# A change to a kernel

A Trainium2 kernel in raw Bass for eight cores. Each change is traced through the code before it is run; then its result is given, and at the end why.

## The inputs

From the reference program:

~~~python
kernel_name = 'mk_adj_preln_d2_adj_r2_20bb8a'
~~~

The reference program's inputs, by name, type and shape, before any split over the cores:

~~~text
x: float32 [8, 1024, 128]
adj: float32 [1024, 1024]
L0_gnn_Ws: float32 [3, 128, 128]
L0_gnn_bias: float32 [128]
L1_gnn_weight_1: float32 [128, 128, 7]
~~~

## The kernel

This version passes the check below. Parts that the changes do not touch are left out, as marked.

~~~python
from contextlib import ExitStack
import concourse.bass as bass
from concourse import mybir
F32 = mybir.dt.float32
F16 = mybir.dt.float16
BF16 = mybir.dt.bfloat16
I32 = mybir.dt.int32
ALU = mybir.AluOpType
ACT = mybir.ActivationFunctionType
AX = mybir.AxisListType
CORES = 8
P = 128
EXPONENT = 0x7F800000
ONE_ULP = 1 << 23
BIAS = 127
LEAST_DEGREE = 2.0 ** -45
PART_LOG = 14
PART = 2.0 ** PART_LOG
H_SCALE = 2.0 ** 11
ROW_ROOT = 32.5
EPS = 1e-5
SCALE_FIELD = 189
BATCHES = ((0, 1), (2,), (3,), (4,), (5,), (6,), (7,), (8,))
def build(nc, x, adj_t, w0, bias, w1, out):
    _, M, F = x.shape
    N = M * P
    HALF = N // 2
    Q = M // 2
    with ExitStack() as ctx:
        def sb(name, shape, dt=F32):
            return ctx.enter_context(nc.sbuf_tensor(name, shape, dt))
        def sem(name):
            return ctx.enter_context(nc.semaphore(name))
        A32 = sb("A32", [P, M, M, P])
        ATh = sb("ATh", [P, M, M, P], F16)
        ATl = sb("ATl", [P, M, M, P], F16)
        AZh = sb("AZh", [P, M, P], F16)
        AZl = sb("AZl", [P, M, P], F16)
        x_in = sb("x_in", [P, M, F])
        xb = sb("xb", [P, M, F])
        xn = sb("xn", [P, M, F])
        x2 = sb("x2", [P, M, F])
        R0 = sb("R0", [P, M, F])
        G = sb("G", [P, M, F])
        HW = sb("HW", [P, M, 2, F])
        HV = sb("HV", [P, M, 4, F])
        XV = sb("XV", [P, M, F])
        R = sb("R", [P, M, F])
# ... lines 49 to 54 left out
        wcat = [sb("w0_in", [P, 3, F]), sb("w1_in", [P, 7, F])]
        NB = [3, 4]
# ... lines 57 to 70 left out
        gmax = sb("gmax", [P, M + 1])
        gmax_bf = gmax[:, :].bitcast(BF16).rearrange("p (m h) -> p m h", h=2)
        gpow, scale, back = (sb(n, [P, M + 1]) for n in "gpow scale back".split())
        root_in, root, positive, rinv0, rinv, d0, d1, d2, dp, dinv, drho, dr2 = (
            sb(n, [P, M]) for n in "root_in root positive rinv0 rinv d0 d1 d2 dp dinv drho dr2".split())
        zw0, zrow1, alpha0, alpha1, ev2, ev3, ev4 = (
            sb(n, [P, M]) for n in "zw0 zrow1 alpha0 alpha1 ev2 ev3 ev4".split())
        squares = sb("squares", [P, 5])
# ... lines 79 to 82 left out
        wscale1, wback1, k0, c1k, dk = (
            sb(n, [P, 1]) for n in "wscale1 wback1 k0 c1k dk".split())
        c0, c0inv, c1, c1inv, c2, c2inv, c3, c3inv, c4, c4inv, grow, growp, growi, q2, q2p, q2i = (
            sb(n, [P, 1]) for n in
            "c0 c0inv c1 c1inv c2 c2inv c3 c3inv c4 c4inv grow growp growi q2 q2p q2i".split())
        def bank(name):
            return ctx.enter_context(nc.psum_tensor(name, [P, 512], F32))
        psY = [bank("psY0"), bank("psY1")]
        psT = [bank("psT0"), bank("psT1")]
        psW = [bank(f"psW{i}") for i in range(4)]
        Y_BANKS = (psY[0], psY[1], psW[0], psW[1], psW[2], psW[3], psT[0], psT[1])
        HW_BANKS = Y_BANKS[Q:]
        deg_ps = psY[0][:, 0:M]
        total_ps = psY[1][:, 0:M + 1]
        f_ps = psY[1][:, M + 1:M + 2]
        x_landed = [sem(f"x_landed{a}") for a in range(2)]
        adj_landed = [sem(f"adj_landed{k}") for k in range(M)]
        (w0_landed, w1_landed, bias_landed, out_landed, consts, ident_made, dve_step, w0_ready, w1_ready,
         gram, gram_max, total, scaled, at_hi, at_lo, at_lo_last, zd_hi, zd_lo,
         ln_var, ln_sd, ln_shift, xn_act, xn_pool, xn_dve, xT_done, hT_hi, hT_lo,
         w_hi, w_lo, w1_scaled, g_done, hw_done, hw_copied, g_copied, degrees, root_in_ready, root_ready, f_col, f_sum, z_scale,
         b_squares, b_roots, b_cols, b_row_ps, b_row, b_bc_ps, b_bound_read,
         z_hi, z_lo, y_done, r_made, r0_done, xb_done, x2_done, hv_ps, hv_copied, xv_made,
         result_made) = (sem(n) for n in """w0_landed w1_landed bias_landed out_landed consts ident_made dve_step w0_ready
         w1_ready gram gram_max total scaled at_hi at_lo at_lo_last zd_hi zd_lo
         ln_var ln_sd ln_shift xn_act xn_pool xn_dve xT_done hT_hi hT_lo
         w_hi w_lo w1_scaled g_done hw_done hw_copied g_copied degrees root_in_ready root_ready f_col f_sum z_scale
         b_squares b_roots b_cols b_row_ps b_row b_bc_ps b_bound_read
         z_hi z_lo y_done r_made r0_done xb_done x2_done hv_ps hv_copied xv_made result_made""".split())
        def half(a):
            return slice(a * HALF, (a + 1) * HALF)
        def node_tile(t):
            return slice(t * P, (t + 1) * P)
        def tiles(a):
            return range(a * Q, (a + 1) * Q)
        def in_bank(t):
            return slice((t % Q) * F, (t % Q + 1) * F)
        def g_tile(t):
            return psW[t // Q][:, in_bank(t)]
        def y_tile(p, t):
            if p == 2:
                return Y_BANKS[Q + t // 2][:, t % 2 * F:(t % 2 + 1) * F]
            return Y_BANKS[t][:, 0:F]
        def slot(r):
            return r + 1
        def batch_of(r):
            return [i for i, b in enumerate(BATCHES) if slot(r) in b][0]
        def y_count(p, t):
            return p * M + t + 1
        def z_ready(p, k):
            return p * M + k + 1
        def r_count(p, t):
            return {0: 0, 2: M, 3: 2 * M}[p] + t + 1
        def upper_half(ap):
            return ap.bitcast(BF16).rearrange("p (i h) -> p i h", h=2)[:, :, 1]
        block = ctx.enter_context(nc.Block())
        @block.sync
        def _(sp):
            def load_block(r):
                sp.dma_start(A32[:, r, :, :].rearrange("p k i -> p (k i)"), adj_t[r]).then_inc(adj_landed[r], 16)
            sp.dma_start(x_in[:, 0:Q, :], x[:, 0:Q, :]).then_inc(x_landed[0], 16)
            sp.dma_start(wcat[0][:, :, :], w0).then_inc(w0_landed, 16)
            sp.dma_start(x_in[:, Q:M, :], x[:, Q:M, :]).then_inc(x_landed[1], 16)
            for r in range(M):
                load_block(r)
            sp.dma_start(wcat[1][:, :, :], w1).then_inc(w1_landed, 16)
            sp.dma_start(bias_b[:, :], bias.partition_broadcast(P)).then_inc(bias_landed, 16)
            for t in range(M):
                sp.wait_ge(result_made, t + 1)
                sp.dma_start(out[t], result[:, t, :]).then_inc(out_landed, 16)
            sp.wait_ge(out_landed, 16 * M)
        @block.gpsimd
        def _(pool):
            nc.gpsimd.memset(ident[:, :], 0.0).then_inc(ident_made, 1)
            pool.wait_ge(ident_made, 1)
            nc.gpsimd.affine_select(out=ident[:, :], in_=ident[:, :], compare_op=ALU.not_equal, fill=1.0, base=0,
                                    pattern=[[-1, P]], channel_multiplier=1).then_inc(ident_made, 1)
            def zero_diagonal(out_ap, in_ap, done):
                nc.gpsimd.affine_select(out=out_ap, in_=in_ap, compare_op=ALU.not_equal, fill=0.0, base=0,
                                        pattern=[[-1, P]], channel_multiplier=1).then_inc(done, 1)
            def zero_hi(r):
                pool.wait_ge(at_hi, r + 1)
                zero_diagonal(AZh[:, r, :], ATh[:, r, r, :], zd_hi)
            def zero_lo(r):
                if r == M - 1:
                    pool.wait_ge(at_lo_last, 1)
                else:
                    pool.wait_ge(at_lo, r + 1)
                zero_diagonal(AZl[:, r, :], ATl[:, r, r, :], zd_lo)
            pool.wait_ge(w0_landed, 16)
            nc.gpsimd.tensor_tensor(wcat[0][:, 1, :], wcat[0][:, 1, :], wcat[0][:, 0, :], ALU.subtract).then_inc(w0_ready, 1)
            pool.wait_ge(w0_ready, 1)
            nc.gpsimd.tensor_scalar(wcat[0][:, 0, :], wcat[0][:, 0, :], 2.0, 1.0, ALU.mult, ALU.mult).then_inc(w0_ready, 1)
            pool.wait_ge(ln_shift, 1)
            for t in tiles(1):
                nc.gpsimd.tensor_scalar(xn[:, t, :], x_in[:, t, :], rstd[:, t:t + 1], shift[:, t:t + 1],
                                        ALU.mult, ALU.add).then_inc(xn_pool, 1)
            for r in range(M):
                zero_hi(r)
                zero_lo(r)
            pool.wait_ge(z_scale, 1)
            pool.wait_ge(w1_landed, 16)
            nc.gpsimd.tensor_tensor(wcat[1][:, 0:3, :], wcat[1][:, 0:3, :], wcat[1][:, 4:7, :], ALU.add).then_inc(w1_ready, 1)
            pool.wait_ge(bias_landed, 16)
            for a in range(2):
                pool.wait_ge(x_landed[a], 16)
                nc.gpsimd.tensor_tensor(xb[:, a * Q:(a + 1) * Q, :], x_in[:, a * Q:(a + 1) * Q, :],
                                        bias_b[:, :].unsqueeze(1).broadcast_to([P, Q, F]), ALU.add).then_inc(xb_done, 1)
            for a in range(2):
                pool.wait_ge(hw_copied, 2 * (a + 1))
# ... lines 193 to 195 left out
            for a in range(2):
                pool.wait_ge(ln_shift, 2 + a)
                t = tiles(a)[3]
                nc.gpsimd.tensor_scalar(xn[:, t, :], x2[:, t, :], rstd[:, t:t + 1], shift[:, t:t + 1],
                                        ALU.mult, ALU.add).then_inc(xn_pool, 1)
            for t in range(M):
                pool.wait_ge(x2_done, t + 1)
# ... lines 203 to 205 left out
        def _(act):
            def deviation(call, s):
                act.wait_ge(ln_var, call + 1)
                nc.scalar.activation(sd[:, s], var[:, s], ACT.Sqrt).then_inc(ln_sd, 1)
            def normalise(call, src, ts):
                act.wait_ge(ln_shift, call + 1)
                for t in ts:
                    nc.scalar.activation(xn[:, t, :], src[:, t, :], ACT.Identity, scale=rstd[:, t:t + 1],
                                         bias=shift[:, t:t + 1]).then_inc(xn_act, 1)
            def adjacency_hi(r):
                act.wait_ge(adj_landed[r], 16)
                act.wait_ge(scaled, batch_of(r) + 1)
                nc.scalar.activation(ATh[:, r, :, :], A32[:, r, :, :], ACT.Copy,
                                     scale=scale[:, slot(r):slot(r) + 1]).then_inc(at_hi, 1)
            def transposed(call, ps):
                act.wait_ge(xT_done, call + 1)
                nc.scalar.activation(hT[:, half(call)], ps[:, :], ACT.Relu, scale=1 / H_SCALE).then_inc(hT_hi, 1)
            def transposed_hi(call, ps):
                act.wait_ge(xT_done, call + 1)
                nc.scalar.activation(hTh[:, half(call % 2)], ps[:, :], ACT.Relu).then_inc(hT_hi, 1)
            def weights_hi():
                act.wait_ge(w1_scaled, 1)
                act.wait_ge(w1_ready, 1)
                nc.scalar.activation(Wh[:, :], wcat[1][:, 0:NB[1], :].rearrange("p k o -> p (k o)"), ACT.Copy,
                                     scale=wscale1[:, :]).then_inc(w_hi, 1)
            def split_hi(p, k, src, s):
                nc.scalar.activation(Zh[p % 2][:, k, :], src, ACT.Copy, scale=s).then_inc(z_hi, 1)
            def hw_to_sbuf(i):
                act.wait_ge(hw_done, i + 1)
                ps = HW_BANKS[i][:, :].rearrange("p (t w f) -> p t w f", t=2, w=2)
                nc.scalar.activation(HW[:, 2 * i:2 * i + 2, :, :], ps, ACT.Copy).then_inc(hw_copied, 1)
            def hv_to_sbuf(t):
                act.wait_ge(hv_ps, t + 1)
                nc.scalar.activation(HV[:, t, :, :].rearrange("p v f -> p (v f)"), psY[t % 2][:, :], ACT.Copy,
                                     scale=wback1[:, :]).then_inc(hv_copied, 1)
            act.wait_ge(consts, 5)
            nc.scalar.activation(first_root[:, :], seed[:, :], ACT.Sqrt)
            act.wait_ge(ident_made, 2)
            nc.scalar.activation(ident_bf[:, :], ident[:, :], ACT.Copy).then_inc(ident_made, 1)
            deviation(0, slice(0, M))
            normalise(0, x_in, tiles(0))
            adjacency_hi(0)
            transposed(0, psW[2])
            adjacency_hi(1)
            transposed(1, psW[3])
            for r in range(2, M):
                adjacency_hi(r)
            for a in range(2):
                act.wait_ge(g_done, (a + 1) * Q)
                nc.scalar.activation(G[:, a * Q:(a + 1) * Q, :].rearrange("p t f -> p (t f)"), psW[a][:, :],
                                     ACT.Copy).then_inc(g_copied, 1)
            act.wait_ge(root_in_ready, 1)
            nc.scalar.activation(root[:, :], root_in[:, :], ACT.Sqrt).then_inc(root_ready, 1)
            act.wait_ge(z_scale, 1)
            for k in range(M):
                act.wait_ge(g_copied, k // Q + 1)
                split_hi(0, k, G[:, k, :], zw0[:, k:k + 1])
            for i in range(Q):
                hw_to_sbuf(i)
            act.wait_ge(b_squares, 1)
            nc.scalar.activation(bcols[:, :], squares[:, :], ACT.Sqrt).then_inc(b_roots, 1)
            act.wait_ge(z_scale, 2)
            for t in range(M):
# ... lines 269 to 271 left out
            deviation(1, slice(0, Q))
            normalise(1, x2, tiles(0)[:1])
            transposed_hi(2, psW[0])
            act.wait_ge(z_scale, 3)
            hv_to_sbuf(0)
# ... lines 277 to 294 left out
        def _(pe):
            def norm_transposes(call, ps):
                for t in tiles(call % 2):
                    last = nc.tensor.transpose(ps[:, in_bank(t)], xn[:, t, :], ident[:, :])
                last.then_inc(xT_done, 1)
            def gram_of(blocks, ps):
                for i, b in enumerate(blocks):
                    last = nc.tensor.matmul(ps, upper_half(b), upper_half(b), start=(i == 0), stop=(i == len(blocks) - 1))
                return last
            def gram_bank(s):
                b = [i for i, batch in enumerate(BATCHES) if s in batch][0]
                i = BATCHES[b].index(s)
                return psT[b % 2][:, i * P:(i + 1) * P]
            def adjacency_gram(r):
                pe.wait_ge(adj_landed[r], 16)
                gram_of([A32[:, r, k, :] for k in range(M)], gram_bank(slot(r))).then_inc(gram, 1)
            def batch_total(b):
                pe.wait_ge(gram_max, b + 1)
                if b > 0:
                    pe.wait_ge(scaled, b)
                s = slice(BATCHES[b][0], BATCHES[b][-1] + 1)
                nc.tensor.matmul(total_ps[:, s], ones_bf[:, :], gmax_bf[:, s, 1], start=True, stop=True).then_inc(total, 1)
            def state_weights(out_ps, t, blocks):
                pe.wait_ge(hT_hi, t // Q + 1)
                return nc.tensor.matmul(out_ps, hT[:, node_tile(t)], wcat[0][:, blocks, :].rearrange("p k o -> p (k o)"),
                                        start=True, stop=True)
            def split_degrees(r):
                pe.wait_ge(at_hi, r + 1)
                pe.wait_ge(at_lo, r + 1)
                others = [k for k in range(M) if k != r]
                for part in (ATh, ATl):
                    for k in others:
                        nc.tensor.matmul(deg_ps[:, r:r + 1], part[:, r, k, :], ones_16[:, :],
                                         start=(part is ATh and k == others[0]), stop=False)
                pe.wait_ge(zd_hi, r + 1)
                nc.tensor.matmul(deg_ps[:, r:r + 1], AZh[:, r, :], ones_16[:, :], start=False, stop=False)
                pe.wait_ge(zd_lo, r + 1)
                nc.tensor.matmul(deg_ps[:, r:r + 1], AZl[:, r, :], ones_16[:, :], start=False, stop=True).then_inc(degrees, 1)
            def keep_clock_up(ps, n):
                for _ in range(n):
                    nc.tensor.matmul(ps[:, :], ident_bf[:, :], idle_src[:, :], start=True, stop=True)
            def first_products(t):
                state_weights(g_tile(t), t, slice(0, 1)).then_inc(g_done, 1)
            def second_products(i):
                for t in (2 * i, 2 * i + 1):
                    last = state_weights(HW_BANKS[i][:, t % 2 * 2 * F:(t % 2 + 1) * 2 * F], t, slice(1, 3))
                last.then_inc(hw_done, 1)
            def adjacency(p, t, k):
                if p < 2 and k == t:
                    return AZh[:, t, :], AZl[:, t, :]
                return ATh[:, t, k, :], ATl[:, t, k, :]
# ... lines 346 to 386 left out
            def hv_products(t):
                if t >= 2:
                    pe.wait_ge(hv_copied, t - 1)
                pe.wait_ge(w_lo, 1)
                pe.wait_ge(hT_lo, t // Q + 1)
                h, l, ps = hTh[:, node_tile(t)], hTl[:, node_tile(t)], psY[t % 2][:, :]
                nc.tensor.matmul(ps, h, Wh[:, :], start=True, stop=False)
                nc.tensor.matmul(ps, h, Wl[:, :], start=False, stop=False)
                nc.tensor.matmul(ps, l, Wh[:, :], start=False, stop=True).then_inc(hv_ps, 1)
            def column_of_product(k):
                for t in range(M):
                    product(2, t, [k])
            pe.wait_ge(ident_made, 3)
            pe.wait_ge(consts, 5)
            def gram_and_total(r, ps, fill):
                adjacency_gram(r)
                keep_clock_up(ps, fill)
                batch_total(r)
            keep_clock_up(psT[1], 2)
            pe.wait_ge(w0_ready, 2)
            gram_of([wcat[0][:, i, :] for i in range(NB[0])], gram_bank(0)).then_inc(gram, 1)
            keep_clock_up(psT[1], 2)
            gram_and_total(0, psT[1], 1)
            gram_and_total(1, psT[0], 1)
            pe.wait_ge(xn_act, Q)
            norm_transposes(0, psW[2])
            gram_and_total(2, psT[1], 1)
            pe.wait_ge(xn_pool, Q)
            norm_transposes(1, psW[3])
            adjacency_gram(3)
            split_degrees(0)
            batch_total(3)
            adjacency_gram(4)
            split_degrees(1)
            batch_total(4)
            adjacency_gram(5)
            keep_clock_up(psT[0], 1)
            split_degrees(2)
            batch_total(5)
            for t in tiles(0):
                first_products(t)
            adjacency_gram(6)
            split_degrees(3)
            batch_total(6)
            adjacency_gram(7)
            keep_clock_up(psT[0], 1)
            batch_total(7)
            split_degrees(4)
            for t in tiles(1):
                first_products(t)
            split_degrees(5)
            second_products(0)
            split_degrees(6)
            second_products(1)
            split_degrees(7)
            second_products(2)
            pe.wait_ge(f_col, 1)
            nc.tensor.matmul(f_ps, ones_bf[:, :], squares_bf[:, 1:2, 1], start=True, stop=True).then_inc(f_sum, 1)
            second_products(3)
            for k in range(M):
                for t in (0, 1):
# ... lines 448 to 452 left out
            pe.wait_ge(w1_ready, 1)
            gram_of([wcat[1][:, i, :] for i in range(NB[1])], psY[0][:, 0:P]).then_inc(gram, 1)
            product(0, 4, range(Q, M))
            product(0, 5, range(M))
# ... lines 457 to 470 left out
            product(1, M - 2, range(Q))
            pe.wait_ge(xn_act, Q + 1)
            pe.wait_ge(xn_dve, 1)
            pe.wait_ge(xn_pool, Q + 1)
            norm_transposes(2, psW[0])
            product(1, M - 2, range(Q, M))
# ... lines 477 to 481 left out
            hv_products(3)
            pe.wait_ge(xn_act, Q + 2)
            pe.wait_ge(xn_dve, 2)
            pe.wait_ge(xn_pool, Q + 2)
            norm_transposes(3, psW[1])
            column_of_product(1)
# ... lines 488 to 503 left out
        def _(dve):
            steps = [0]
            def step(instruction):
                instruction.then_inc(dve_step, 1)
                steps[0] += 1
                return steps[0]
            def tile_statistics(t, src, made=0):
                if made:
                    dve.wait_ge(x2_done, made)
                return step(nc.vector.bn_stats(bn6[:, t, :], src[:, t, :]))
            def norm_variance(ts, statistics):
                for t, n in zip(ts, statistics):
                    dve.wait_ge(dve_step, n)
                    last = nc.vector.bn_aggr(moments[:, t, :], bn6[:, t, :])
                dve.wait_ge(dve_step, step(last))
                s = slice(ts[0], ts[-1] + 1)
                nc.vector.tensor_scalar(var[:, s], moments[:, s, 1], EPS, None, ALU.add).then_inc(ln_var, 1)
            def norm_factors(call, s):
                dve.wait_ge(ln_sd, call + 1)
                n = step(nc.vector.reciprocal(r0[:, s], sd[:, s]))
                dve.wait_ge(dve_step, n)
                n = step(nc.vector.tensor_tensor(nt[:, s], r0[:, s], var[:, s], ALU.mult))
                dve.wait_ge(dve_step, n)
                n = step(nc.vector.scalar_tensor_tensor(nt2[:, s], nt[:, s], -0.5 * H_SCALE, r0[:, s], ALU.mult, ALU.mult))
                dve.wait_ge(dve_step, n)
                n = step(nc.vector.scalar_tensor_tensor(rstd[:, s], nt2[:, s], 1.5 * H_SCALE, r0[:, s], ALU.add, ALU.mult))
                dve.wait_ge(dve_step, n)
                nc.vector.scalar_tensor_tensor(shift[:, s], moments[:, s, 0], -1.0, rstd[:, s], ALU.mult,
                                               ALU.mult).then_inc(ln_shift, 1)
            def normalise(src, ts):
                for t in ts:
                    last = nc.vector.tensor_scalar(xn[:, t, :], src[:, t, :], moments[:, t, 0:1], rstd[:, t:t + 1],
                                                   ALU.subtract, ALU.mult)
                last.then_inc(xn_dve, 1)
            def transposed_lo(call, ps):
                h = half(call % 2)
                dve.wait_ge(hT_hi, call + 1)
                nc.vector.scalar_tensor_tensor(hTl[:, h], ps[:, :], 0.0, hTh[:, h], ALU.max, ALU.subtract).then_inc(hT_lo, 1)
            def power_of_two(out_ap, in_ap):
                return step(nc.vector.tensor_scalar(out_ap.bitcast(I32), in_ap.bitcast(I32), EXPONENT, None, ALU.bitwise_and))
            def half_exponent(out_ap, in_ap):
                return step(nc.vector.tensor_scalar(out_ap.bitcast(I32), in_ap.bitcast(I32), 1, EXPONENT,
                                                    ALU.logical_shift_right, ALU.bitwise_and))
            def inverse_power(out_ap, pow_ap, log):
                return nc.vector.tensor_scalar(out_ap.bitcast(I32), pow_ap.bitcast(I32), -1.0,
                                               float((2 * BIAS + log) * ONE_ULP), ALU.mult, ALU.add)
            def inverse_root(out_ap, half_ap, log):
                return nc.vector.tensor_scalar(out_ap.bitcast(I32), half_ap.bitcast(I32), -1.0,
                                               float((SCALE_FIELD + log) * ONE_ULP), ALU.mult, ALU.add)
            def batch_maximum(b):
                dve.wait_ge(gram, sum(len(batch) for batch in BATCHES[:b + 1]))
                n = len(BATCHES[b])
                s = slice(BATCHES[b][0], BATCHES[b][-1] + 1)
                nc.vector.tensor_reduce(gmax[:, s], psT[b % 2][:, 0:n * P].rearrange("p (m i) -> p m i", m=n), AX.X,
                                        ALU.max).then_inc(gram_max, 1)
            def batch_scale(b):
                dve.wait_ge(total, b + 1)
                s = slice(BATCHES[b][0], BATCHES[b][-1] + 1)
                n = half_exponent(gpow[:, s], total_ps[:, s])
                dve.wait_ge(dve_step, n)
                inverse_root(scale[:, s], gpow[:, s], PART_LOG).then_inc(scaled, 1)
                return n
            def adjacency_lo(r):
                dve.wait_ge(at_hi, r + 1)
                ks = slice(0, M)
                if r == M - 1:
                    nc.vector.scalar_tensor_tensor(ATl[:, r, r, :], A32[:, r, r, :], scale[:, slot(r):slot(r) + 1],
                                                   ATh[:, r, r, :], ALU.mult, ALU.subtract).then_inc(at_lo_last, 1)
                    ks = slice(0, M - 1)
                nc.vector.scalar_tensor_tensor(ATl[:, r, ks, :], A32[:, r, ks, :], scale[:, slot(r):slot(r) + 1],
                                               ATh[:, r, ks, :], ALU.mult, ALU.subtract).then_inc(at_lo, 1)
            def weights_lo():
                dve.wait_ge(w_hi, 1)
                nc.vector.scalar_tensor_tensor(Wl[:, :], wcat[1][:, 0:NB[1], :].rearrange("p k o -> p (k o)"), wscale1[:, :],
                                               Wh[:, :], ALU.mult, ALU.subtract).then_inc(w_lo, 1)
            def split_lo(p, k, src, s):
                nc.vector.scalar_tensor_tensor(Zl[p % 2][:, k, :], src, s, Zh[p % 2][:, k, :], ALU.mult,
                                               ALU.subtract).then_inc(z_lo, 1)
            nc.vector.memset(seed[:, :], 1.0).then_inc(consts, 1)
            nc.vector.memset(ones_bf[:, :], 1.0).then_inc(consts, 1)
            nc.vector.memset(ones_16[:, :], 1.0).then_inc(consts, 1)
            nc.vector.memset(ones_rows_bf[:, :], 1.0).then_inc(consts, 1)
            nc.vector.memset(idle_src[:, :], 0.0).then_inc(consts, 1)
            dve.wait_ge(x_landed[0], 16)
            statistics = [tile_statistics(t, x_in) for t in tiles(0)]
            dve.wait_ge(x_landed[1], 16)
            statistics += [tile_statistics(t, x_in) for t in tiles(1)]
            norm_variance(range(M), statistics)
            norm_factors(0, slice(0, M))
            batch_maximum(0)
            batch_scale(0)
            batch_maximum(1)
            batch_scale(1)
            adjacency_lo(0)
            batch_maximum(2)
            batch_scale(2)
            adjacency_lo(1)
            batch_maximum(3)
            batch_maximum(4)
            batch_scale(3)
            adjacency_lo(2)
            batch_scale(4)
            batch_maximum(5)
            adjacency_lo(3)
            batch_scale(5)
            batch_maximum(6)
            adjacency_lo(4)
            batch_scale(6)
            batch_maximum(7)
            adjacency_lo(5)
            dve.wait_ge(dve_step, batch_scale(7))
            n_back = step(nc.vector.tensor_scalar(back[:, :].bitcast(I32), gpow[:, :].bitcast(I32),
                                                  float((2 * BIAS - SCALE_FIELD - PART_LOG) * ONE_ULP), None, ALU.add))
            nc.vector.tensor_scalar(k0[:, :], scale[:, 0:1], 1 / 4, 2.0 ** 40, ALU.mult, ALU.min)
            adjacency_lo(6)
            adjacency_lo(7)
            dve.wait_ge(degrees, M)
            dve.wait_ge(dve_step, n_back)
            nc.vector.scalar_tensor_tensor(root_in[:, :], deg_ps, LEAST_DEGREE, back[:, 1:M + 1], ALU.max,
                                           ALU.mult).then_inc(root_in_ready, 1)
            n_pos = step(nc.vector.tensor_scalar(positive[:, :], deg_ps, 0.0, None, ALU.is_gt))
            dve.wait_ge(root_in_ready, 1)
            n = step(nc.vector.reciprocal(rinv0[:, :], root_in[:, :]))
            dve.wait_ge(dve_step, n)
            n_rinv = step(nc.vector.tensor_tensor(rinv[:, :], rinv0[:, :], positive[:, :], ALU.mult))
            dve.wait_ge(dve_step, n_rinv)
            nc.vector.tensor_reduce(squares[:, 1:2], rinv[:, :], AX.X, ALU.max).then_inc(f_col, 1)
            dve.wait_ge(root_ready, 1)
            n = step(nc.vector.reciprocal(d0[:, :], root[:, :]))
            dve.wait_ge(dve_step, n)
            n = step(nc.vector.tensor_tensor(d1[:, :], d0[:, :], root_in[:, :], ALU.mult))
            n_dp = step(nc.vector.tensor_tensor(dp[:, :], d0[:, :], positive[:, :], ALU.mult))
            dve.wait_ge(dve_step, n)
            n = step(nc.vector.scalar_tensor_tensor(d2[:, :], d1[:, :], -0.5, d0[:, :], ALU.mult, ALU.mult))
            dve.wait_ge(f_sum, 1)
            n_f = half_exponent(fpow[:, :], f_ps)
            dve.wait_ge(dve_step, n)
            n_d = step(nc.vector.scalar_tensor_tensor(dinv[:, :], d2[:, :], 1.5, dp[:, :], ALU.add, ALU.mult))
            dve.wait_ge(dve_step, n_f)
            n = step(inverse_root(frinv[:, :], fpow[:, :], 0))
            dve.wait_ge(dve_step, n)
            nc.vector.tensor_scalar(zw0[:, :], dinv[:, :], frinv[:, :], k0[:, :], ALU.mult, ALU.mult).then_inc(z_scale, 1)
            n_c0 = step(nc.vector.tensor_scalar(c0[:, :], frinv[:, :], k0[:, :], None, ALU.mult))
            n_2 = step(nc.vector.tensor_tensor(drho[:, :], rinv[:, :], gmax[:, 1:M + 1], ALU.mult))
            nc.vector.tensor_reduce(squares[:, 0:1], gmax[:, 1:M + 1], AX.X, ALU.max)
            nc.vector.tensor_scalar(squares[:, 4:5], gmax[:, 0:1], 1.0, None, ALU.mult)
            dve.wait_ge(dve_step, n_c0)
            n_c0 = step(inverse_power(c0inv[:, :], c0[:, :], 0))
            dve.wait_ge(dve_step, n_2)
            n_2 = step(nc.vector.tensor_tensor(dr2[:, :], drho[:, :], rinv[:, :], ALU.mult))
            dve.wait_ge(dve_step, n_2)
            n_sq = step(nc.vector.tensor_reduce(squares[:, 2:3], dr2[:, :], AX.X, ALU.max))
            dve.wait_ge(dve_step, n_c0)
            n_alpha = step(nc.vector.scalar_tensor_tensor(alpha0[:, :], dinv[:, :], c0inv[:, :], back[:, 1:M + 1],
                                                          ALU.mult, ALU.mult))
            for k in range(M):
                dve.wait_ge(z_hi, z_ready(0, k))
                split_lo(0, k, G[:, k, :], zw0[:, k:k + 1])
            dve.wait_ge(dve_step, n_alpha)
            def first_sum(t):
                dve.wait_ge(y_done, t + 1)
                dve.wait_ge(hw_copied, t // 2 + 1)
                nc.vector.scalar_tensor_tensor(R[:, t, :], y_tile(0, t), alpha0[:, t:t + 1], HW[:, t, 1, :],
                                               ALU.mult, ALU.subtract).then_inc(r_made, 1)
            def first_lo(t):
                dve.wait_ge(r_made, r_count(0, t))
                dve.wait_ge(z_hi, z_ready(1, t))
                split_lo(1, t, R[:, t, :], zrow1[:, t:t + 1])
            first_sum(0)
            first_sum(1)
            dve.wait_ge(gram, M + 2)
            dve.wait_ge(dve_step, n_sq)
            nc.vector.tensor_reduce(squares[:, 3:4], psY[0][:, 0:P], AX.X, ALU.max).then_inc(b_squares, 1)
            first_sum(2)
            dve.wait_ge(b_roots, 1)
            nc.vector.tensor_scalar(bcolp[:, :].bitcast(I32), bcols[:, :].bitcast(I32), EXPONENT, None,
                                    ALU.bitwise_and).then_inc(b_cols, 1)
            first_sum(3)
            dve.wait_ge(b_row_ps, 1)
            n = step(nc.vector.tensor_reduce(bmax[:, :], psY[0][0:5, 0:P], AX.X, ALU.max))
            dve.wait_ge(dve_step, n)
            nc.vector.tensor_scalar(bdiag[:, :], ident_bf[0:5, 0:5], bmax[:, :], None, ALU.mult).then_inc(b_row, 1)
            first_sum(4)
            dve.wait_ge(b_bc_ps, 1)
            nc.vector.tensor_scalar(bound[:, :], psY[0][:, 0:5], 2.0, 2.0 ** -50, ALU.mult, ALU.max).then_inc(b_bound_read, 1)
            dve.wait_ge(b_bound_read, 1)
            n = step(nc.vector.tensor_scalar(grow[:, :], bound[:, 2:3], ROW_ROOT, 1.0, ALU.mult, ALU.add))
# ... lines 691 to 697 left out
            n = step(inverse_power(growi[:, :], growp[:, :], -1))
            dve.wait_ge(dve_step, n_2)
            dve.wait_ge(dve_step, n)
            n = step(nc.vector.tensor_scalar(c1[:, :], c1k[:, :], growi[:, :], None, ALU.mult))
            dve.wait_ge(dve_step, n)
            nc.vector.tensor_scalar(zrow1[:, :], dinv[:, :], c1[:, :], None, ALU.mult).then_inc(z_scale, 1)
            n_c1 = step(inverse_power(c1inv[:, :], c1[:, :], 0))
            first_sum(5)
            for t in range(4):
                first_lo(t)
            first_sum(6)
            for t in range(4, 6):
                first_lo(t)
            first_sum(7)
            for t in range(6, M):
                first_lo(t)
            nc.vector.tensor_scalar(wback1[:, :], bound[:, 3:4], 0.5 / (PART * H_SCALE), None, ALU.mult)
            dve.wait_ge(dve_step, n_w)
            nc.vector.tensor_scalar(q2[:, :], bound[:, 0:1], ROW_ROOT, 1.0, ALU.mult, ALU.add).then_inc(w1_scaled, 1)
            n = step(nc.vector.tensor_scalar(c2inv[:, :], bound[:, 3:4], 4 / PART, None, ALU.mult))
            dve.wait_ge(w1_scaled, 1)
            n_q = power_of_two(q2p[:, :], q2[:, :])
            dve.wait_ge(dve_step, n_c1)
            n_alpha = step(nc.vector.scalar_tensor_tensor(alpha1[:, :], dinv[:, :], c1inv[:, :], back[:, 1:M + 1],
                                                          ALU.mult, ALU.mult))
            dve.wait_ge(dve_step, n)
            n = step(inverse_power(c2[:, :], c2inv[:, :], 0))
            nc.vector.tensor_scalar(ev2[:, :], back[:, 1:M + 1], c2inv[:, :], None, ALU.mult)
            dve.wait_ge(dve_step, n_q)
            n_q = step(inverse_power(q2i[:, :], q2p[:, :], -1))
            n_3 = step(nc.vector.tensor_scalar(c3inv[:, :], c2inv[:, :], q2p[:, :], 2.0, ALU.mult, ALU.mult))
            dve.wait_ge(dve_step, n)
            dve.wait_ge(dve_step, n_q)
            n = step(nc.vector.tensor_scalar(c3[:, :], c2[:, :], q2i[:, :], None, ALU.mult))
            dve.wait_ge(dve_step, n_3)
            n_4 = step(nc.vector.tensor_scalar(c4inv[:, :], c3inv[:, :], q2p[:, :], 2.0, ALU.mult, ALU.mult))
            nc.vector.tensor_scalar(ev3[:, :], back[:, 1:M + 1], c3inv[:, :], None, ALU.mult)
            dve.wait_ge(dve_step, n)
            nc.vector.tensor_scalar(c4[:, :], c3[:, :], q2i[:, :], None, ALU.mult).then_inc(z_scale, 1)
            dve.wait_ge(dve_step, n_4)
            n_ev = step(nc.vector.tensor_scalar(ev4[:, :], back[:, 1:M + 1], c4inv[:, :], None, ALU.mult))
            weights_lo()
            def second_state(t):
                dve.wait_ge(y_done, y_count(1, t))
                nc.vector.scalar_tensor_tensor(x2[:, t, :], y_tile(1, t), alpha1[:, t:t + 1], R0[:, t, :],
                                               ALU.mult, ALU.add).then_inc(x2_done, 1)
                return tile_statistics(t, x2, t + 1)
            def hv_lo(t):
                dve.wait_ge(hv_copied, t + 1)
                dve.wait_ge(z_hi, z_ready(2, t))
                split_lo(2, t, HV[:, t, 0, :], c2[:, :])
            dve.wait_ge(dve_step, n_alpha)
            dve.wait_ge(r0_done, 2)
            norm_variance(tiles(0), [second_state(t) for t in tiles(0)])
            norm_factors(1, slice(0, Q))
            normalise(x2, tiles(0)[1:3])
            statistics = [second_state(t) for t in tiles(1)[:2]]
            transposed_lo(2, psW[0])
            statistics += [second_state(t) for t in tiles(1)[2:]]
            norm_variance(tiles(1), statistics)
            norm_factors(2, slice(Q, M))
            normalise(x2, tiles(1)[1:3])
            dve.wait_ge(z_scale, 3)
            hv_lo(0)
            hv_lo(1)
            transposed_lo(3, psW[1])
            for t in range(2, M):
                hv_lo(t)
            dve.wait_ge(dve_step, n_ev)
            for p, v, ev, s in ((2, 1, ev2, c3), (3, 2, ev3, c4)):
                for t in range(M):
# ... lines 769 to 781 left out
_INS = ["x", "adj", "L0_gnn_Ws", "L0_gnn_bias", "L1_gnn_weight_1"]
def kernel(**inputs):
# ... lines 784 to 789 left out
    B, N, F = a["x"].shape
    M = N // P
# ... lines 792 to 797 left out
    for name in _INS:
        shape = a[name].shape[1:] if name == "x" else a[name].shape
        args.append(nc.dram_tensor(f"in_{name}_dram", shape, _mybir.dt.from_np(a[name].dtype), kind="ExternalInput").ap())
    args.append(nc.dram_tensor("out_0_dram", (M, P, F), _mybir.dt.float32, kind="ExternalOutput").ap())
# ... lines 802 to 806 left out
~~~

## The check

Each version is built for the chip and then run in the instruction-level simulator with its race detector on. The run must end, and the outputs must be finite and agree with the reference within bounds. A version can fail by a data race, a semaphore race, a deadlock, NaN or inf, wrong values, a read of memory that it has not written, or a refusal by the build. The simulator fills memory that was never written with NaN and refuses most reads of bytes that still belong to an earlier tile.

## Change 1, to the kernel above

~~~diff
--- before.py
+++ after.py
@@ -20,7 +20,7 @@
 ROW_ROOT = 32.5
 EPS = 1e-5
 SCALE_FIELD = 189
-BATCHES = ((0, 1), (2,), (3,), (4,), (5,), (6,), (7,), (8,))
+BATCHES = ((0,), (1,), (2, 3), (4, 5), (6, 7, 8))
 def build(nc, x, adj_t, w0, bias, w1, out):
     _, M, F = x.shape
     N = M * P
@@ -124,7 +124,7 @@
                 return Y_BANKS[Q + t // 2][:, t % 2 * F:(t % 2 + 1) * F]
             return Y_BANKS[t][:, 0:F]
         def slot(r):
-            return r + 1
+            return r
         def batch_of(r):
             return [i for i, b in enumerate(BATCHES) if slot(r) in b][0]
         def y_count(p, t):
@@ -141,9 +141,11 @@
             def load_block(r):
                 sp.dma_start(A32[:, r, :, :].rearrange("p k i -> p (k i)"), adj_t[r]).then_inc(adj_landed[r], 16)
             sp.dma_start(x_in[:, 0:Q, :], x[:, 0:Q, :]).then_inc(x_landed[0], 16)
+            load_block(0)
+            sp.dma_start(x_in[:, Q:M, :], x[:, Q:M, :]).then_inc(x_landed[1], 16)
+            load_block(1)
             sp.dma_start(wcat[0][:, :, :], w0).then_inc(w0_landed, 16)
-            sp.dma_start(x_in[:, Q:M, :], x[:, Q:M, :]).then_inc(x_landed[1], 16)
-            for r in range(M):
+            for r in range(2, M):
                 load_block(r)
             sp.dma_start(wcat[1][:, :, :], w1).then_inc(w1_landed, 16)
             sp.dma_start(bias_b[:, :], bias.partition_broadcast(P)).then_inc(bias_landed, 16)
@@ -169,15 +171,17 @@
                 else:
                     pool.wait_ge(at_lo, r + 1)
                 zero_diagonal(AZl[:, r, :], ATl[:, r, r, :], zd_lo)
+            zero_hi(0)
+            zero_lo(0)
             pool.wait_ge(w0_landed, 16)
             nc.gpsimd.tensor_tensor(wcat[0][:, 1, :], wcat[0][:, 1, :], wcat[0][:, 0, :], ALU.subtract).then_inc(w0_ready, 1)
             pool.wait_ge(w0_ready, 1)
             nc.gpsimd.tensor_scalar(wcat[0][:, 0, :], wcat[0][:, 0, :], 2.0, 1.0, ALU.mult, ALU.mult).then_inc(w0_ready, 1)
             pool.wait_ge(ln_shift, 1)
-            for t in tiles(1):
+            for t in tiles(0):
                 nc.gpsimd.tensor_scalar(xn[:, t, :], x_in[:, t, :], rstd[:, t:t + 1], shift[:, t:t + 1],
                                         ALU.mult, ALU.add).then_inc(xn_pool, 1)
-            for r in range(M):
+            for r in range(1, M):
                 zero_hi(r)
                 zero_lo(r)
             pool.wait_ge(z_scale, 1)
@@ -242,14 +246,19 @@
             nc.scalar.activation(first_root[:, :], seed[:, :], ACT.Sqrt)
             act.wait_ge(ident_made, 2)
             nc.scalar.activation(ident_bf[:, :], ident[:, :], ACT.Copy).then_inc(ident_made, 1)
+            adjacency_hi(0)
             deviation(0, slice(0, M))
-            normalise(0, x_in, tiles(0))
-            adjacency_hi(0)
+            adjacency_hi(1)
+            normalise(0, x_in, tiles(1)[:2])
+            adjacency_hi(2)
+            adjacency_hi(3)
+            normalise(0, x_in, tiles(1)[2:])
+            adjacency_hi(4)
+            adjacency_hi(5)
             transposed(0, psW[2])
-            adjacency_hi(1)
             transposed(1, psW[3])
-            for r in range(2, M):
-                adjacency_hi(r)
+            adjacency_hi(6)
+            adjacency_hi(7)
             for a in range(2):
                 act.wait_ge(g_done, (a + 1) * Q)
                 nc.scalar.activation(G[:, a * Q:(a + 1) * Q, :].rearrange("p t f -> p (t f)"), psW[a][:, :],
@@ -402,37 +411,31 @@
                 adjacency_gram(r)
                 keep_clock_up(ps, fill)
                 batch_total(r)
-            keep_clock_up(psT[1], 2)
+            keep_clock_up(psW[0], 4)
+            gram_and_total(0, psW[0], 1)
+            keep_clock_up(psW[0], 2)
+            gram_and_total(1, psW[0], 1)
+            adjacency_gram(2)
+            split_degrees(0)
+            adjacency_gram(3)
+            batch_total(2)
+            adjacency_gram(4)
+            adjacency_gram(5)
+            split_degrees(1)
+            batch_total(3)
+            pe.wait_ge(xn_pool, Q)
+            norm_transposes(0, psW[2])
+            adjacency_gram(6)
+            split_degrees(2)
+            pe.wait_ge(xn_act, Q)
+            norm_transposes(1, psW[3])
+            split_degrees(3)
             pe.wait_ge(w0_ready, 2)
-            gram_of([wcat[0][:, i, :] for i in range(NB[0])], gram_bank(0)).then_inc(gram, 1)
-            keep_clock_up(psT[1], 2)
-            gram_and_total(0, psT[1], 1)
-            gram_and_total(1, psT[0], 1)
-            pe.wait_ge(xn_act, Q)
-            norm_transposes(0, psW[2])
-            gram_and_total(2, psT[1], 1)
-            pe.wait_ge(xn_pool, Q)
-            norm_transposes(1, psW[3])
-            adjacency_gram(3)
-            split_degrees(0)
-            batch_total(3)
-            adjacency_gram(4)
-            split_degrees(1)
+            adjacency_gram(7)
+            gram_of([wcat[0][:, i, :] for i in range(NB[0])], gram_bank(M)).then_inc(gram, 1)
             batch_total(4)
-            adjacency_gram(5)
-            keep_clock_up(psT[0], 1)
-            split_degrees(2)
-            batch_total(5)
-            for t in tiles(0):
-                first_products(t)
-            adjacency_gram(6)
-            split_degrees(3)
-            batch_total(6)
-            adjacency_gram(7)
-            keep_clock_up(psT[0], 1)
-            batch_total(7)
             split_degrees(4)
-            for t in tiles(1):
+            for t in range(M):
                 first_products(t)
             split_degrees(5)
             second_products(0)
@@ -586,40 +589,36 @@
             nc.vector.memset(idle_src[:, :], 0.0).then_inc(consts, 1)
             dve.wait_ge(x_landed[0], 16)
             statistics = [tile_statistics(t, x_in) for t in tiles(0)]
+            batch_maximum(0)
             dve.wait_ge(x_landed[1], 16)
-            statistics += [tile_statistics(t, x_in) for t in tiles(1)]
+            statistics += [tile_statistics(t, x_in) for t in tiles(1)[:1]]
+            batch_scale(0)
+            statistics += [tile_statistics(t, x_in) for t in tiles(1)[1:]]
             norm_variance(range(M), statistics)
+            batch_maximum(1)
+            adjacency_lo(0)
+            batch_scale(1)
             norm_factors(0, slice(0, M))
-            batch_maximum(0)
-            batch_scale(0)
-            batch_maximum(1)
-            batch_scale(1)
-            adjacency_lo(0)
             batch_maximum(2)
             batch_scale(2)
             adjacency_lo(1)
+            adjacency_lo(2)
             batch_maximum(3)
+            batch_scale(3)
+            adjacency_lo(3)
+            adjacency_lo(4)
             batch_maximum(4)
-            batch_scale(3)
-            adjacency_lo(2)
-            batch_scale(4)
-            batch_maximum(5)
-            adjacency_lo(3)
-            batch_scale(5)
-            batch_maximum(6)
-            adjacency_lo(4)
-            batch_scale(6)
-            batch_maximum(7)
+            dve.wait_ge(dve_step, batch_scale(4))
             adjacency_lo(5)
-            dve.wait_ge(dve_step, batch_scale(7))
             n_back = step(nc.vector.tensor_scalar(back[:, :].bitcast(I32), gpow[:, :].bitcast(I32),
                                                   float((2 * BIAS - SCALE_FIELD - PART_LOG) * ONE_ULP), None, ALU.add))
-            nc.vector.tensor_scalar(k0[:, :], scale[:, 0:1], 1 / 4, 2.0 ** 40, ALU.mult, ALU.min)
+            dve.wait_ge(scaled, len(BATCHES))
+            nc.vector.tensor_scalar(k0[:, :], scale[:, M:M + 1], 1 / 4, 2.0 ** 40, ALU.mult, ALU.min)
             adjacency_lo(6)
             adjacency_lo(7)
             dve.wait_ge(degrees, M)
             dve.wait_ge(dve_step, n_back)
-            nc.vector.scalar_tensor_tensor(root_in[:, :], deg_ps, LEAST_DEGREE, back[:, 1:M + 1], ALU.max,
+            nc.vector.scalar_tensor_tensor(root_in[:, :], deg_ps, LEAST_DEGREE, back[:, 0:M], ALU.max,
                                            ALU.mult).then_inc(root_in_ready, 1)
             n_pos = step(nc.vector.tensor_scalar(positive[:, :], deg_ps, 0.0, None, ALU.is_gt))
             dve.wait_ge(root_in_ready, 1)
@@ -644,9 +643,9 @@
             dve.wait_ge(dve_step, n)
             nc.vector.tensor_scalar(zw0[:, :], dinv[:, :], frinv[:, :], k0[:, :], ALU.mult, ALU.mult).then_inc(z_scale, 1)
             n_c0 = step(nc.vector.tensor_scalar(c0[:, :], frinv[:, :], k0[:, :], None, ALU.mult))
-            n_2 = step(nc.vector.tensor_tensor(drho[:, :], rinv[:, :], gmax[:, 1:M + 1], ALU.mult))
-            nc.vector.tensor_reduce(squares[:, 0:1], gmax[:, 1:M + 1], AX.X, ALU.max)
-            nc.vector.tensor_scalar(squares[:, 4:5], gmax[:, 0:1], 1.0, None, ALU.mult)
+            n_2 = step(nc.vector.tensor_tensor(drho[:, :], rinv[:, :], gmax[:, 0:M], ALU.mult))
+            nc.vector.tensor_reduce(squares[:, 0:1], gmax[:, 0:M], AX.X, ALU.max)
+            nc.vector.tensor_scalar(squares[:, 4:5], gmax[:, M:M + 1], 1.0, None, ALU.mult)
             dve.wait_ge(dve_step, n_c0)
             n_c0 = step(inverse_power(c0inv[:, :], c0[:, :], 0))
             dve.wait_ge(dve_step, n_2)
@@ -654,7 +653,7 @@
             dve.wait_ge(dve_step, n_2)
             n_sq = step(nc.vector.tensor_reduce(squares[:, 2:3], dr2[:, :], AX.X, ALU.max))
             dve.wait_ge(dve_step, n_c0)
-            n_alpha = step(nc.vector.scalar_tensor_tensor(alpha0[:, :], dinv[:, :], c0inv[:, :], back[:, 1:M + 1],
+            n_alpha = step(nc.vector.scalar_tensor_tensor(alpha0[:, :], dinv[:, :], c0inv[:, :], back[:, 0:M],
                                                           ALU.mult, ALU.mult))
             for k in range(M):
                 dve.wait_ge(z_hi, z_ready(0, k))
@@ -718,11 +717,11 @@
             dve.wait_ge(w1_scaled, 1)
             n_q = power_of_two(q2p[:, :], q2[:, :])
             dve.wait_ge(dve_step, n_c1)
-            n_alpha = step(nc.vector.scalar_tensor_tensor(alpha1[:, :], dinv[:, :], c1inv[:, :], back[:, 1:M + 1],
+            n_alpha = step(nc.vector.scalar_tensor_tensor(alpha1[:, :], dinv[:, :], c1inv[:, :], back[:, 0:M],
                                                           ALU.mult, ALU.mult))
             dve.wait_ge(dve_step, n)
             n = step(inverse_power(c2[:, :], c2inv[:, :], 0))
-            nc.vector.tensor_scalar(ev2[:, :], back[:, 1:M + 1], c2inv[:, :], None, ALU.mult)
+            nc.vector.tensor_scalar(ev2[:, :], back[:, 0:M], c2inv[:, :], None, ALU.mult)
             dve.wait_ge(dve_step, n_q)
             n_q = step(inverse_power(q2i[:, :], q2p[:, :], -1))
             n_3 = step(nc.vector.tensor_scalar(c3inv[:, :], c2inv[:, :], q2p[:, :], 2.0, ALU.mult, ALU.mult))
@@ -731,11 +730,11 @@
             n = step(nc.vector.tensor_scalar(c3[:, :], c2[:, :], q2i[:, :], None, ALU.mult))
             dve.wait_ge(dve_step, n_3)
             n_4 = step(nc.vector.tensor_scalar(c4inv[:, :], c3inv[:, :], q2p[:, :], 2.0, ALU.mult, ALU.mult))
-            nc.vector.tensor_scalar(ev3[:, :], back[:, 1:M + 1], c3inv[:, :], None, ALU.mult)
+            nc.vector.tensor_scalar(ev3[:, :], back[:, 0:M], c3inv[:, :], None, ALU.mult)
             dve.wait_ge(dve_step, n)
             nc.vector.tensor_scalar(c4[:, :], c3[:, :], q2i[:, :], None, ALU.mult).then_inc(z_scale, 1)
             dve.wait_ge(dve_step, n_4)
-            n_ev = step(nc.vector.tensor_scalar(ev4[:, :], back[:, 1:M + 1], c4inv[:, :], None, ALU.mult))
+            n_ev = step(nc.vector.tensor_scalar(ev4[:, :], back[:, 0:M], c4inv[:, :], None, ALU.mult))
             weights_lo()
             def second_state(t):
                 dve.wait_ge(y_done, y_count(1, t))
~~~

### Trace

1. The hunks, in order.
   - `BATCHES` becomes `((0,), (1,), (2, 3), (4, 5), (6, 7, 8))`, and `slot(r)` becomes `r`. The w0 gram moves from slot 0 to slot M=8.
   - SP: the order of the loads changes (x half 0, block 0, x half 1, block 1, w0, blocks 2 to 7).
   - Pool: `zero_hi(0)`/`zero_lo(0)` move ahead of the w0 work. Pool normalises `tiles(0)` instead of `tiles(1)`, and the loop runs from 1.
   - ACT: `adjacency_hi`, `deviation`, `normalise` (now `tiles(1)`) and `transposed` are reordered.
   - PE: the prologue is reordered. Idle matmuls go to psW[0]; grams use psT, totals psY[1], degrees psY[0].
   - DVE: statistics, maxima, scales and lows are reordered. `k0` reads `scale[:, M:M + 1]` after a new wait on `scaled`.
   - `back` and `gmax` slices move from `1:M + 1` to `0:M`, and for `gmax` also from column 0 to column M.

2. Slots and shapes. `batch_of` for r = 0..7 gives 0, 1, 2, 2, 3, 3, 4, 4. `gram_bank(8)` is batch 4, i=2, so psT[0] columns 256 to 383. Batch 4 uses 384 of 512 columns, within one bank. `batch_maximum(4)` reads `0:3*P` and writes `gmax[:, 6:9]` of a 9-column tile. The total for batch 4 writes `total_ps[:, 6:9]`. All of this is in range.

3. Count of `gram`. PE issues 0, 1, 2, 3, 4, 5, 6, 7, w0. DVE thresholds are 1, 2, 4, 6, 9, and the ninth increment is w0's. Does each threshold cover exactly its batch? Threshold 4 follows grams 0 to 3, threshold 6 grams 0 to 5, threshold 9 everything. The later `dve.wait_ge(gram, M + 2)` needs 10, which is 9 plus the w1 gram. The counts hold.

4. Reuse of the psT banks.
   - psT[0] is written for batch 0, then by `adjacency_gram(2)`. Before that, `batch_total(1)` has waited `gram_max` >= 2, so maximum 0 is done.
   - psT[1]: gram 4 follows `batch_total(2)`, which waits `gram_max` >= 3, so maximum 1 is done.
   - psT[0]: gram 6 follows `batch_total(3)`, `gram_max` >= 4, so maximum 2 is done.
   - Can PE write a bank during the DVE read? During maximum 2 (psT[0]) PE sits in `batch_total(2)`. During maximum 3 (psT[1]) PE runs `split_degrees(1)` in psY[0]. During maximum 4 PE waits in `batch_total(4)`. No bank is shared at any of these times.

5. Several groups in one bank. Grams 6, 7 and w0 each use `start=True` in psT[0]. The Trainium skill's PSUM page says `first_mm` clears the bits of the whole bank over the quadrants written, but not the data. Each gram runs `start` to `stop` before the next group opens in that bank: between grams 6 and 7 come only degrees (psY[0]) and transposes (psW[2], psW[3]). Completed sums in other columns keep their data. The degree columns are likewise closed one r at a time, with no other group in psY[0] during this span.

6. psY[1] totals. `batch_total(b)` waits `scaled` >= b, and `batch_scale(b-1)` raises it after waiting for its own read of `total_ps`. So no PE write meets that read. `f_ps` waits `f_col`, which DVE raises after all five scales. The idle matmuls fill psW[0]. Its next contents are `first_products`, later on PE with `start=True`, and ACT reads only after `g_done` >= 4. The idle operands are guarded by `ident_made` 3 and `consts` 5.

7. Is there a cycle among the waits? Hand run:
   - PE gram 0; DVE maximum 0; PE total 1; DVE scale 0 gives `scaled` 1; ACT hi(0) gives `at_hi` 1.
   - DVE finishes the variance; ACT `deviation` raises `ln_sd`. PE gram 1, DVE maximum 1, `adjacency_lo(0)` (`at_hi` 1 is present), PE total 2, scale 1 gives `scaled` 2, ACT hi(1) gives `at_hi` 2. `norm_factors` has `ln_sd` 1 and raises `ln_shift`.
   - Pool has done zero 0 (`at_hi` 1, `at_lo` 1), so `split_degrees(0)` finishes and gram 3 follows. DVE maximum 2, total 3, `scaled` 3.
   - ACT: normalise tiles 4 and 5, hi(2), hi(3) give `at_hi` 4. DVE lo(1) and lo(2) give `at_lo` 3.

8. The middle and end of that run.
   - PE grams 4 and 5 make `gram` 6. `split_degrees(1)` needs `zd_hi`/`zd_lo` 2; Pool reaches r=1 after w0 and its `tiles(0)` normalise, both available.
   - DVE maximum 3, total 4, `scaled` 4. ACT finishes tiles 6 and 7, then hi(4) and hi(5). DVE lo(3) and lo(4) need `at_hi` 4 and 5.
   - PE gets `xn_pool` 4, transposes half 0, gram 6, degrees 2; `xn_act` 4, transposes half 1, degrees 3 (`at_lo` 4, before DVE blocks on `gram` 9). Then gram 7 and w0.
   - DVE maximum 4, PE total 5, `scaled` 5. ACT has both `xT_done` counts, raises `hT_hi` to 2, then hi(6) and hi(7). DVE lo(5), lo(6), lo(7) need `at_hi` 6, 7, 8. Pool supplies zeros 4 to 7, `zero_lo(7)` through `at_lo_last`. PE passes degrees 4 and the first products.
   No cycle appears.

9. Normalise halves. `norm_transposes(0)` reads tiles 0 to 3, written by Pool (`xn_pool` 4). `norm_transposes(1)` reads tiles 4 to 7, written by ACT in two calls of two (`xn_act` 4). Later thresholds `Q + 1` and `Q + 2` still start from 4. Is the second-layer overwrite of `xn`, `rstd` and `shift` ordered after these new readers? Pool and ACT raise their counts on completion, PE waits on them, then come `hT_hi`, the products and `y_done`, which DVE waits on in `second_state`. The chain orders both. `x_in` is covered since `ln_shift` follows statistics that waited both `x_landed` semaphores.

10. `adjacency_lo(r)` reads `scale` without a direct wait on its DVE writer. It waits `at_hi` >= r+1; ACT makes hi in r order, and each waited `scaled` >= `batch_of(r) + 1`. For lo(4) this is `scaled` 4. Ordered.

11. `back` reads all of `gpow`; its wait takes the step number of `batch_scale(4)`'s `half_exponent`, the last `gpow` write on DVE. `k0` reads column 8 of `scale`, written just before by the last `inverse_root`. The skill's Vector page warns that DRAIN does not make a same-engine read safe, so this needs a semaphore: `dve.wait_ge(scaled, len(BATCHES))` waits 5, the fifth increment. It closes.

12. Statistics with interleaved steps. `batch_scale(0)` takes a step number between tiles 4 and 5, so the statistics numbers are 1 to 5, then 7, 8, 9. `norm_variance` waits each recorded number, and DVE alone raises `dve_step` in queue order. Correct.

13. Re-indexed consumers. `root_in`, `alpha0`, `alpha1`, `ev2`, `ev3`, `ev4` use `back[:, 0:M]`; `drho` and `squares[:, 0:1]` use `gmax[:, 0:M]`; `squares[:, 4:5]` uses column M. No printed old index is left. `gmax` batch 4 was complete before DVE saw `total` 5. The left-out DVE lines around `c1k` and `wscale1` are unseen; the printed code feeds that stage through `bound`, whose column order is unchanged.

14. Second use of psW[2]: ACT reads it in `transposed(0)`, and `second_products(0)` writes it after `first_products(7)` waited `hT_hi` >= 2. psT[0] for `second_products(2)` comes after maximum 4. Both ordered. w0 reads on PE follow `w0_ready` 2.

15. Weighing: no printed line breaks an order, a count or an index. The riskiest new access is `k0`'s read of `scale[:, M:M + 1]`, closed by the `scaled` wait of 5; next is the w0 gram sharing psT[0], closed by threshold 9. The forecast is a pass, with what doubt remains in the left-out lines.

Verdict before the run: it passes the check (chance of passing: 88 in 100).

### Result

The version passed the check. It also gave the right result on a Trainium2 chip.

## Why change 1 passed

A near version failed with a data race:

~~~text
RaceCondition: Single-core race (core 0)
READ(scale) without proper synchronization with prior op WRITE(scale) which is DVE instruction #47, but this READ is only synchronized with DVE instructions through #46.
Prior Instruction I-2475 : DVE TensorScalarPtr wait:S[dve_step]>=18 out=[dt.int32@scale_set+6:[[9, 128], [1, 3]]] in=[dt.int32@gpow_set+6:[[9, 128], [1, 3]], -1, 1702887424] op0=AluOpType.mult reverse0=False op1=AluOpType.add reverse1=False apply_transpose=False is_tensor_scalar_addr=False is_scalar_tensor_tensor=False is_tensor_tensor_scan=False negate_second_output=False  update:S[scaled]++1
[cut]
~~~

From that version to this one:

~~~diff
--- before.py
+++ after.py
@@ -613,4 +613,5 @@
             n_back = step(nc.vector.tensor_scalar(back[:, :].bitcast(I32), gpow[:, :].bitcast(I32),
                                                   float((2 * BIAS - SCALE_FIELD - PART_LOG) * ONE_ULP), None, ALU.add))
+            dve.wait_ge(scaled, len(BATCHES))
             nc.vector.tensor_scalar(k0[:, :], scale[:, M:M + 1], 1 / 4, 2.0 ** 40, ALU.mult, ALU.min)
             adjacency_lo(6)
~~~

The easiest place to break is `k0`. It used to read `scale[:, 0:1]`, slot 0, written in batch 0. DVE had already waited `at_hi` 1 in `adjacency_lo(0)`, and ACT raises that only after `scaled` 1, so the old read was covered.

After the change it reads `scale[:, M:M + 1]`, column 8, which `batch_scale(4)` writes. The wait on the step number from `batch_scale(4)` covers only its `half_exponent`, because `inverse_root` raises `scaled` instead. `adjacency_lo(5)` waits `at_hi` 6, which carries `scaled` 4 at most. `dve.wait_ge(scaled, len(BATCHES))` waits for 5 and closes it.

The near version lacks exactly that line. Its message names the write: `scale_set+6`, three columns (6 to 8), waiting `dve_step` >= 18 and raising `scaled`. The count is 8 statistics, 1 aggregate, 4 norm factors and 5 half exponents, which is 18. The read was ordered only through DVE #46 while the write is #47; #46 is likely that `half_exponent`.

The deciding rule comes from the message, and the Trainium skill's Vector page agrees that DRAIN does not make a same-engine read safe: a DVE read after a DVE write needs a wait or an explicit drain. Grams, banks and thresholds also close, and the chip run was right.

The trace in hindsight. Step 11 decided it and picked the very line the near version lacks.

Step 5 is false in "between grams 6 and 7 come only degrees (psY[0]) and transposes (psW[2], psW[3])": `norm_transposes(0, psW[2])` precedes `adjacency_gram(6)`, so only psW[3] is transposed there. Its conclusion stands.

Step 11 is loose in "written just before": `adjacency_lo(5)` and the `back` write stand between `inverse_root` and `k0`.

Step 9 rests partly on the left-out `product`, and step 13 left the `c1k` and `wscale1` lines open; the pass settles both for this run.

To carry over. When a re-indexing makes a DVE instruction read a column written by a later DVE instruction, check which semaphore that writer itself raises: a wait on its predecessor's `dve_step` number does not cover it.
